# A change to a kernel

A Trainium2 kernel in raw Bass. Each change is traced through the code before it is run; then its result is given, and at the end why.

## The inputs

From the reference program:

~~~python
kernel_name = 'mk_adaln_d1_jaxref_r8_5b7c06'
~~~

The reference program's inputs, by name, type and shape:

~~~text
L0_attn_u: float32 [32, 256, 128]
L0_attn_pre_norm_w: float32 [128]
L0_attn_in_proj_w: float32 [384, 128]
L0_attn_short_w: float32 [384, 1, 3]
L0_attn_short_b: float32 [384]
L0_attn_log_poles: float32 [128, 16, 1]
L0_attn_residues: float32 [128, 16]
L0_attn_D_skip: float32 [128]
L0_attn_out_proj_w: float32 [128, 128]
L0_attn_post_norm_w: float32 [128]
L0_attn_l1_w: float32 [336, 128]
L0_attn_l2_w: float32 [336, 128]
L0_attn_l3_w: float32 [128, 336]
L0_ffn_gate_w: float32 [2, 128]
L0_ffn_w1: float32 [2, 128, 512]
L0_ffn_b1: float32 [2, 512]
L0_ffn_w2: float32 [2, 512, 128]
L0_ffn_b2: float32 [2, 128]
L0_ffn_sw1: float32 [128, 512]
L0_ffn_sb1: float32 [512]
L0_ffn_sw2: float32 [512, 128]
L0_ffn_sb2: float32 [128]
L0_c: float32 [32, 128]
L0_wmod: float32 [128, 768]
~~~

## The kernel

This version passes the check below. Parts that the changes do not touch are left out, as marked.

~~~python
from contextlib import ExitStack
import concourse.bass as bass
from concourse import mybir
F32 = mybir.dt.float32
F32R = mybir.dt.float32r
BF16 = mybir.dt.bfloat16
ALU = mybir.AluOpType
ACT = mybir.ActivationFunctionType
ds = bass.ds
P = 128
LN_EPS = 1e-5
RMS_EPS = 1e-6
TILES = 4
GT = TILES * P
def pack_columns(widths):
    at, out = 0, {}
    for name, w in widths:
        out[name] = (at, at + w)
        at += w
    return out, at
def setup_columns(batch, poles, length):
    return pack_columns([("cT", batch), ("residues", poles), ("log_poles", poles), ("d_skip", 1),
                         ("short_w", 9), ("short_b", 3), ("pre_w", 1), ("post_w", 1), ("gate", 2),
                         ("ident", P), ("time", length)])
def weight_columns(hidden):
    return pack_columns([("out", P), ("down", 3 * hidden), ("up_b", 3 * hidden // P)])
def split_columns(ff, hidden):
    return pack_columns([("l1", ff), ("l2", ff), ("up", 3 * hidden), ("gate", P)])
def adaln_block(nc, x, setup, wmod, win, weights, raw, l3w, rows, out, batch, length, poles, ff, hidden):
    TOK = batch * length
    NG = TOK // GT
    NT = TOK // P
    SEQ = GT // length
    FFC = 3
    FW = ff // FFC
    UP = 3 * hidden // P
    CG = 8
    NCG = P // CG
    PARTS = 3
    REG = PARTS * CG * NT
    HW = 3 * P
    SLOTS = 4
# ... lines 43 to 46 left out
    raw_w = split_w - P
    MOD = 7
    with ExitStack() as ctx:
        def sb(name, shape, dt=F32):
            return ctx.enter_context(nc.sbuf_tensor(name, shape, dt))
        def sem(name):
            return ctx.enter_context(nc.semaphore(name))
        bank = [ctx.enter_context(nc.psum_tensor(f"bank{i}", [P, 512], F32)) for i in range(8)]
        filt_dram = nc.dram_tensor("filter_parts", [P, PARTS * HW], BF16)
        mod_dram = nc.dram_tensor("modulation", [batch, MOD * P], F32)
# ... lines 57 to 60 left out
        w_lo = sb("w_lo", [P, split_w], F32R)
        res = sb("res", [P, TOK])
        x2T = sb("x2T", [P, TOK])
        xv = sb("xv", [P, NCG * REG], BF16)
        y_all = xv[:, :].bitcast(F32)
# ... lines 66 to 72 left out
        gate_diff = sb("gate_diff", [P, 1])
        with ExitStack() as early:
            def sb1(name, width, dt=F32):
                return early.enter_context(nc.sbuf_tensor(name, [P, width], dt))
# ... lines 77 to 83 left out
        hid = sb("hid", [P, UP * GT])
        mlp = sb("mlp", [FW, FFC * GT])
        yx, y2, yc, xin, ffo, cent2 = (sb(n, [P, GT]) for n in ("yx", "y2", "yc", "xin", "ffo", "cent2"))
        znorm = hn2 = yx
        zT, h2T, h2T1, h2T0 = ([sb(f"{n}_{h}", [P, GT], F32R) for h in ("hi", "lo")] for n in ("zT", "h2T", "h2T1", "h2T0"))
        mod3 = sb("mod3", [P, SEQ * 4 * P])
        modg = sb("modg", [P, SEQ * P])
        junk2 = sb("junk2", [P, GT], BF16)
        def C(name):
            return cst[:, sc[name][0]:sc[name][1]]
        def W(name):
            return w_sb[:, wc[name][0]:wc[name][1]]
        ident = C("ident")
        decay = [y_all[:, i * length:(i + 1) * length] for i in range(4)]
        filt = y_all[:, 4 * length:5 * length]
        filt_r = y_all[:, 5 * length:6 * length]
        filt_p = xv[:, 14 * length:14 * length + PARTS * HW]
        mod_at = 16 * length
        mod_sb = y_all[0:batch, mod_at:mod_at + MOD * P]
        bias2 = y_all[0:batch, mod_at + MOD * P:mod_at + (MOD + 3) * P]
        sign = y_all[0:batch, mod_at + (MOD + 3) * P:mod_at + (MOD + 5) * P]
        taps_row = y_all[:, mod_at + (MOD + 5) * P:mod_at + (MOD + 11) * P]
        win_sb = y_all[:, mod_at + (MOD + 11) * P:mod_at + (MOD + 14) * P]
        time = y_all[:, mod_at + (MOD + 14) * P:mod_at + (MOD + 14) * P + length]
        raw_sb = x2T[:, TOK - raw_w:TOK]
        wmod_sb = x2T[:, TOK - raw_w - 6 * P:TOK - raw_w]
        names = """setup_in time_in wmod_in win_in raw_in w_in x_in0 x_in1 rows_in mod_out filt_out silu mod_mm mod_a mod_b mod_c mod_ready
        half_set decay_done filt_acc filt_d filt_1 filt_2 filt_3 filt_ready win_scaled w_hi_s w_lo_s gate_set
        mod1_in bn1 mvar1 veps1 rstd1_s cent_s h_s sumsq1_s meps1 rms1_s hnorm_s trh hT_s z_s zx2_s acc_s x2_s tap1 conv_s
        xvT_s trx xv1_s rest_s xv2_s rest_free
        conv_mm y_act y_dve
        yc_s trY yx_s up_mm up_act up_dve outp y2_s sumsq2 meps2 rms2 znorm_s trZ zT_hi zT_lo l3_mm xu_g xu_s ag_s xn_s
        bn2 mvar2 veps2 rstd2_s cent2_s h2_s trH h2T_hi h2T_lo router x1_s x0_s down_mm down_free addb fin
        xin_in mod3_in modg_in stored""".split()
        S = {n: sem(n) for n in names}
        toep_in = [sem(f"toep_in{i}") for i in range(SLOTS)]
        passed = {str(e.engine): sem(f"passed{i}") for i, e in enumerate((nc.scalar, nc.vector, nc.gpsimd))}
        block = ctx.enter_context(nc.Block())
        x_tok = x.rearrange("(t p) c -> p t c", p=P)
        xin3 = xin[:, :].rearrange("p (t c) -> p t c", c=P)
        out_tok = out.rearrange("(t p) c -> p t c", p=P)
        res3 = res[:, :].rearrange("p (t c) -> p t c", c=P)
        def hold(engine, name, value):
            engine.wait_ge(S[name], value)
            engine.sem_inc(passed[str(engine.engine)], 1)
        def tok(s, j):
            return res[:, ds(s * GT + j * P, P)]
        def group(s):
            return res[:, ds(s * GT, GT)]
        def by_channel(ap):
            return ap.rearrange("p (j g c) -> p g c j", j=TILES, c=CG)
        def packed(ap):
            return ap.rearrange("p (g c j) -> p g c j", j=TILES, c=CG)
        def xv_part(n, s):
            v = xv[:, :].rearrange("p (g q) -> p g q", q=REG)[:, :, n * CG * NT:(n + 1) * CG * NT]
            return v.rearrange("p g (c t) -> p g c t", t=NT)[:, :, :, ds(s * TILES, TILES)]
        def y_group(s):
            v = y_all.rearrange("p (g q) -> p g q", q=REG // 2)[:, :, 0:CG * NT]
            return v.rearrange("p g (c t) -> p g c t", t=NT)[:, :, :, ds(s * TILES, TILES)]
        def mod_rows(first, count, s):
            v = mod_dram.ap()[ds(s * SEQ, SEQ), first * P:(first + count) * P]
            return bass.AP(tensor=v.tensor, offset=v.offset, ap=[[0, P]] + [list(d) for d in v.ap])
        def mod_tile(t, row, rows, b):
            at = (b * rows + row) * P
            return t[:, at:at + P]
        def per_sequence(t, row, rows):
            v = t[:, :].rearrange("p (b r c) -> p b r c", b=SEQ, r=rows)[:, :, row:row + 1, :]
            return v.to_broadcast([P, SEQ, TILES // SEQ, P])
        def tiles(ap):
            return ap.rearrange("p (b q c) -> p b q c", b=SEQ, c=P)
        P1_LAG = 4
        def phase1(engine, step):
            for s in range(P1_LAG):
                step(s, s % 2)
            with engine.Fori(P1_LAG // 2, NG // 2) as h:
                step(h * 2, 0, True)
                step(h * 2 + 1, 1, True)
            for s in range(NG, NG + P1_LAG):
                step(s, s % 2)
        def z_bank(n, odd_step, lag):
            return bank[(1, 5)[(odd_step + lag) % 2] + n]
        def has(s, g_lag, loop):
            return loop or 0 <= s - g_lag < NG
        def phase3(engine, step):
            step(0, True, False)
            with engine.Fori(1, NG) as s:
                step(s, True, True)
            step(NG, False, True)
        KS = UP + 2 * FFC
        UB = bank[4:8]
        def up_filled(s, k):
            return s * KS - UP + k + 1
        def up_emptied(s, k):
            return s * (KS // 2) - UP // 2 + k // 2 + 1
        @block.sync
        def _(sp):
            def row_copies(dst, first, count, partitions):
                src = bass.AP(tensor=rows.tensor, offset=first * P, ap=[[0, partitions], [1, count * P]])
                sp.dma_start(dst, src).then_inc(S["rows_in"], 16)
            sp.dma_start(cst[:, :], setup[:, 0:setup_w - length]).then_inc(S["setup_in"], 16)
            sp.dma_start(time, setup[:, setup_w - length:]).then_inc(S["time_in"], 16)
            sp.dma_start(wmod_sb, wmod).then_inc(S["wmod_in"], 16)
            row_copies(bias2, 0, 3, batch)
            row_copies(taps_row, 3, 6, P)
            sp.dma_start(win_sb, win).then_inc(S["win_in"], 16)
            sp.dma_start(res3[:, 0:P1_LAG * TILES, :], x_tok[:, 0:P1_LAG * TILES, :]).then_inc(S["x_in0"], 16)
            sp.dma_start(raw_sb, raw).then_inc(S["raw_in"], 16)
            sp.wait_ge(S["mod_ready"], 1)
            sp.dma_start(mod_dram.ap(), mod_sb).then_inc(S["mod_out"], 16)
            sp.wait_ge(S["mod_out"], 16)
            sp.dma_start(mod1[:, :], mod_rows(0, 2, 0)).then_inc(S["mod1_in"], 16)
            sp.dma_start(res3[:, P1_LAG * TILES:, :], x_tok[:, P1_LAG * TILES:, :]).then_inc(S["x_in1"], 16)
            sp.dma_start(w_sb[:, :], weights).then_inc(S["w_in"], 16)
            sp.dma_start(l3_sb[:, :], l3w).then_inc(S["w_in"], 16)
            sp.wait_ge(S["filt_ready"], 1)
            sp.dma_start(filt_dram.ap(), filt_p).then_inc(S["filt_out"], 16)
            sp.wait_ge(S["filt_out"], 16)
            def load_toeplitz(cg, slot):
                src = filt_dram.ap()[ds(cg * CG, CG), 0:1]
                rows = bass.AP(tensor=src.tensor, offset=src.offset, ap=[[1, P], [HW, CG * PARTS], [1, 2 * P]])
                dst = toep[:, slot * toep_w:(slot + 1) * toep_w].rearrange("p (r k) -> p r k", k=2 * P)
                sp.dma_start(dst, rows).then_inc(toep_in[slot], 16)
            for slot in range(SLOTS):
                load_toeplitz(slot, slot)
            def load_mod1(s):
                sp.wait_ge(S["h_s"], s)
                sp.dma_start(mod1[:, :], mod_rows(0, 2, s)).then_inc(S["mod1_in"], 16)
            with sp.Fori(1, NG) as s:
                load_mod1(s)
            with sp.Fori(1, NCG // SLOTS) as r:
                for slot in range(SLOTS):
                    sp.wait_ge(S["conv_mm"], (r - 1) * SLOTS + slot + 1)
                    load_toeplitz(r * SLOTS + slot, slot)
            sp.wait_ge(S["conv_mm"], NCG)
            sp.dma_start(xin3, x_tok[:, 0:TILES, :]).then_inc(S["xin_in"], 16)
            sp.dma_start(mod3[:, :], mod_rows(2, 4, 0)).then_inc(S["mod3_in"], 16)
            def step(s, mixer, ffn, last=False):
                if mixer and not last:
                    sp.wait_ge(S["xn_s"], s + 1)
                    sp.dma_start(xin3, x_tok[:, ds((s + 1) * TILES, TILES), :]).then_inc(S["xin_in"], 16)
                    sp.wait_ge(S["addb"], s + 1)
                    sp.dma_start(mod3[:, :], mod_rows(2, 4, s + 1)).then_inc(S["mod3_in"], 16)
                if ffn:
                    sp.wait_ge(S["fin"], s)
                    sp.dma_start(out_tok[:, ds((s - 1) * TILES, TILES), :], res3[:, ds((s - 1) * TILES, TILES), :]).then_inc(S["stored"], 16)
                if mixer:
                    if ffn:
                        sp.wait_ge(S["down_free"], s + 1)
                    sp.dma_start(modg[:, :], mod_rows(6, 1, s)).then_inc(S["modg_in"], 16)
            step(0, True, False)
            with sp.Fori(1, NG - 1) as s:
                step(s, True, True)
            step(NG - 1, True, True, last=True)
            step(NG, False, True)
            sp.wait_ge(S["stored"], 16 * NG)
        @block.scalar
        def _(act):
            act.wait_ge(S["setup_in"], 16)
            act.activation(silu_c[:, :], C("cT"), ACT.Silu).then_inc(S["silu"], 1)
            act.wait_ge(S["time_in"], 16)
            for n in range(poles):
                if n >= 4:
                    act.wait_ge(S["filt_acc"], n - 3)
                lp = C("log_poles")[:, n:n + 1]
                act.activation(decay[n % 4], time, ACT.Exp, scale=lp).then_inc(S["decay_done"], 1)
            act.wait_ge(S["raw_in"], 16)
            l12, ups = slice(0, 2 * ff), slice(2 * ff, raw_w)
            act.activation(w_hi[:, l12], raw_sb[:, l12], ACT.Copy, scale=C("post_w"))
            act.activation(w_hi[:, ups], raw_sb[:, ups], ACT.Copy)
            act.wait_ge(S["gate_set"], 1)
            act.activation(w_hi[:, raw_w:], ident, ACT.Identity, scale=0.0, bias=gate_diff[:, :]).then_inc(S["w_hi_s"], 1)
            def step(s, odd, loop=False):
                if has(s, 2, loop):
                    hold(act, "rms1_s", s - 1)
                    if has(s, 3, loop):
                        hold(act, "trh", s - 2)
                    for j in range(TILES):
                        i = act.activation(hnorm[:, j * P:(j + 1) * P], tok(s - 2, j), ACT.Copy, scale=rms[:, j:j + 1])
                    i.then_inc(S["hnorm_s"], 1)
                if has(s, 2, loop):
                    act.wait_ge(S["trh"], s - 1)
                    act.activation(hT[odd][:, :], bank[0][:, :], ACT.Copy).then_inc(S["hT_s"], 1)
                if has(s, 1, loop):
                    hold(act, "h_s", s)
                    for j in range(TILES):
                        i = act.activation(bank[7][:, j * P:(j + 1) * P], tok(s - 1, j), ACT.Square, accum_out=sumsq[:, j:j + 1])
                    i.then_inc(S["sumsq1_s"], 1)
                if has(s, 3, loop):
                    for n, (k, dst, scale) in enumerate(((1, acc1, C("short_w")[:, 5:6]), (2, accv, 1.0))):
                        hold(act, "z_s", (s - 3) * 2 + n + 1)
                        if has(s, 4, loop):
                            hold(act, "xvT_s", s - 3)
                        act.activation(dst[:, :], z_bank(n, odd, 3)[:, :], ACT.Identity, scale=scale,
                                       bias=C("short_b")[:, k:k + 1]).then_inc(S["acc_s"], 1)
                if has(s, 3, loop):
                    hold(act, "zx2_s", s - 2)
                    act.activation(x2T[:, ds((s - 3) * GT, GT)], bank[3][:, :], ACT.Identity,
                                   bias=C("short_b")[:, 0:1]).then_inc(S["x2_s"], 1)
                if has(s, 4, loop):
                    hold(act, "trx", s - 3)
                    act.activation(xv_part(0, s - 4), by_channel(bank[4][:, :]), ACT.Copy).then_inc(S["xv1_s"], 1)
            phase1(act, step)
            def put(cg, b):
                hold(act, "conv_mm", cg + 1)
                act.activation(y_all[:, ds(cg * (REG // 2), CG * NT)], bank[4 + b][:, :], ACT.Copy).then_inc(S["y_act"], 1)
            act.sem_inc(S["y_act"], 1)
            with act.Fori(0, NCG // SLOTS) as r:
                for b in range(0, SLOTS, 2):
                    put(r * SLOTS + b, b)
            def relu(s, k):
                act.wait_ge(S["up_mm"], up_filled(s, k))
                act.activation(hid[:, k * GT:(k + 1) * GT], UB[k % 4][:, :], ACT.Relu,
                               bias=W("up_b")[:, k:k + 1]).then_inc(S["up_act"], 1)
            def step3(s, mixer, ffn):
# ... lines 298 to 320 left out
                if mixer:
                    for n in range(FFC):
                        k = UP + 2 * n
                        act.wait_ge(S["up_mm"], up_filled(s, k))
                        act.activation(mlp[:, n * GT:(n + 1) * GT], UB[k % 4][0:FW, :], ACT.Gelu_apprx_tanh).then_inc(S["up_act"], 1)
                    act.wait_ge(S["trH"], s + 1)
                    act.activation(h2T[0][:, :], bank[1][:, :], ACT.Copy).then_inc(S["h2T_hi"], 1)
            phase3(act, step3)
        @block.vector
        def _(dve):
            dve.wait_ge(S["setup_in"], 16)
            dve.wait_ge(S["mod_mm"], 1)
            m = bank[5][0:batch, :]
            m2 = bank[6][0:batch, 0:2 * P]
            def row(n, count=1):
                return mod_sb[:, n * P:(n + count) * P]
            dve.wait_ge(S["rows_in"], 32)
            dve.tensor_scalar(row(0), m[:, P:2 * P], 1.0, None, ALU.add)
            dve.tensor_copy(row(1), m[:, 0:P])
            dve.tensor_scalar(row(3), m2[:, 0:P], 1.0, None, ALU.add)
            dve.tensor_copy(row(4), m[:, 3 * P:4 * P])
            dve.tensor_scalar(sign[:, 0:P], m[:, 2 * P:3 * P], 0.0, 2.0, ALU.is_ge, ALU.mult)
            dve.tensor_scalar(sign[:, P:2 * P], m2[:, P:2 * P], 0.0, 2.0, ALU.is_ge, ALU.mult)
            dve.tensor_copy(row(2), m[:, 2 * P:3 * P])
            dve.tensor_copy(row(6), m2[:, P:2 * P])
            dve.tensor_tensor(bias2[:, 0:P], bias2[:, 0:P], bias2[:, P:2 * P], ALU.add).then_inc(S["mod_a"], 1)
            dve.wait_ge(S["mod_a"], 1)
            dve.tensor_tensor(bias2[:, 0:P], bias2[:, 0:P], bias2[:, 2 * P:3 * P], ALU.add)
            dve.tensor_scalar(sign, sign, -1.0, None, ALU.add)
            for n in (2, 6):
                i = dve.scalar_tensor_tensor(row(n), row(n), -1.0, row(n), ALU.mult, ALU.max)
            i.then_inc(S["mod_b"], 1)
            dve.wait_ge(S["mod_b"], 1)
            for n, at_s in ((2, 0), (6, P)):
                i = dve.scalar_tensor_tensor(row(n), row(n), 0.25, sign[:, at_s:at_s + P], ALU.max, ALU.mult)
            i.then_inc(S["mod_c"], 1)
            dve.wait_ge(S["mod_c"], 1)
            dve.tensor_tensor(row(5), row(6), bias2[:, 0:P], ALU.mult).then_inc(S["mod_ready"], 1)
            for n in range(poles):
                dve.wait_ge(S["decay_done"], n + 1)
                r = C("residues")[:, n:n + 1]
                if n == 0:
                    dve.tensor_scalar(filt, decay[0], r, None, ALU.mult).then_inc(S["filt_acc"], 1)
                else:
                    dve.wait_ge(S["filt_acc"], n)
                    dve.scalar_tensor_tensor(filt, decay[n % 4], r, filt, ALU.mult, ALU.add).then_inc(S["filt_acc"], 1)
            dve.memset(filt_p, 0.0).then_inc(S["filt_d"], 1)
            dve.wait_ge(S["filt_acc"], poles)
            dve.tensor_tensor(filt[:, 0:1], filt[:, 0:1], C("d_skip"), ALU.add).then_inc(S["filt_d"], 1)
            dve.wait_ge(S["filt_d"], 2)
            taps = [filt_p[:, n * HW + P - 1:n * HW + P - 1 + length] for n in range(PARTS)]
            dve.tensor_copy(taps[0], filt).then_inc(S["filt_1"], 1)
            dve.wait_ge(S["filt_1"], 1)
            dve.tensor_tensor(filt_r, filt, taps[0], ALU.subtract).then_inc(S["filt_2"], 1)
            dve.wait_ge(S["filt_2"], 1)
            dve.tensor_copy(taps[1], filt_r).then_inc(S["filt_3"], 1)
            dve.wait_ge(S["filt_3"], 1)
            dve.tensor_tensor(taps[2], filt_r, taps[1], ALU.subtract).then_inc(S["filt_ready"], 1)
            dve.wait_ge(S["win_in"], 16)
            dve.tensor_scalar(win_x1[:, :], win_sb[:, P:2 * P], C("pre_w"), None, ALU.mult)
            for k in range(3):
                for n, at_w in enumerate((0, 2 * P)):
                    at = (3 * n + k) * P
                    i = dve.scalar_tensor_tensor(win_taps[:, at:at + P], win_sb[:, at_w:at_w + P], C("pre_w"), taps_row[:, at:at + P],
                                                 ALU.mult, ALU.mult)
            i.then_inc(S["win_scaled"], 1)
            dve.tensor_tensor(gate_diff[:, :], C("gate")[:, 1:2], C("gate")[:, 0:1], ALU.subtract).then_inc(S["gate_set"], 1)
            dve.wait_ge(S["w_hi_s"], 1)
            high = w_hi[:, :].bitcast(F32)
            dve.scalar_tensor_tensor(w_lo[:, 0:2 * ff], raw_sb[:, 0:2 * ff], C("post_w"), high[:, 0:2 * ff], ALU.mult, ALU.subtract)
            dve.tensor_tensor(w_lo[:, 2 * ff:raw_w], raw_sb[:, 2 * ff:], high[:, 2 * ff:raw_w], ALU.subtract)
            dve.scalar_tensor_tensor(w_lo[:, raw_w:], high[:, raw_w:], -1.0, gate_diff[:, :].to_broadcast([P, P]),
                                     ALU.mult, ALU.add).then_inc(S["w_lo_s"], 1)
            dve.wait_ge(S["mod_out"], 16)
            dve.wait_ge(S["filt_out"], 16)
            def normalise(s, dst, cent, rows, scale_row, shift_row, tag, rstd_tag):
                for j in range(TILES):
                    i = dve.scalar_tensor_tensor(cent(j), tok(s, j), mv[:, 2 * j:2 * j + 1],
                                                 mod_tile(rows, scale_row[0], scale_row[1], j * P // length),
                                                 ALU.subtract, ALU.mult)
                i.then_inc(S[tag], 1)
                dve.wait_ge(S[tag], s + 1)
                dve.wait_ge(S[rstd_tag], s + 1)
                for j in range(TILES):
                    i = dve.scalar_tensor_tensor(dst(j), cent(j), rstd[:, j:j + 1],
                                                 mod_tile(rows, shift_row[0], shift_row[1], j * P // length),
                                                 ALU.mult, ALU.add)
                return i
            def statistics(s, bn, mvar):
                for j in range(TILES):
                    i = dve.bn_stats(stats[:, 6 * j:6 * j + 6], tok(s, j))
                i.then_inc(S[bn], 1)
                hold(dve, bn, s + 1)
                for j in range(TILES):
                    i = dve.bn_aggr(mv[:, 2 * j:2 * j + 2], stats[:, 6 * j:6 * j + 6])
                i.then_inc(S[mvar], 1)
                dve.wait_ge(S[mvar], s + 1)
            def step(s, odd, loop=False):
                if has(s, 0, loop):
                    dve.wait_ge(S["x_in0"], 16)
                    if loop:
                        dve.wait_ge(S["x_in1"], 16)
                    statistics(s, "bn1", "mvar1")
                if has(s, 3, loop):
                    def tap(lag):
                        v = acc1[:, :].rearrange("p (b t) -> p b t", t=length)[:, :, lag:length]
                        z = z_bank(0, odd, 3)[:, :].rearrange("p (b t) -> p b t", t=length)[:, :, 0:length - lag]
                        return dve.scalar_tensor_tensor(v, z, C("short_w")[:, 5 - lag:6 - lag], v, ALU.mult, ALU.add)
                    dve.wait_ge(S["acc_s"], (s - 3) * 2 + 1)
                    tap(1).then_inc(S["tap1"], 1)
                    dve.wait_ge(S["tap1"], s - 2)
                    tap(2).then_inc(S["conv_s"], 1)
                if has(s, 4, loop):
                    dve.wait_ge(S["xv1_s"], s - 3)
                    dve.wait_ge(S["rest_free"], s - 3)
                    dve.tensor_tensor(packed(rest[:, :]), by_channel(bank[4][:, :]), xv_part(0, s - 4),
                                      ALU.subtract).then_inc(S["rest_s"], 1)
                if has(s, 0, loop):
                    dve.wait_ge(S["mod1_in"], (s + 1) * 16)
                    normalise(s, lambda j: tok(s, j), lambda j: tok(s, j), mod1, (0, 2), (1, 2), "cent_s", "rstd1_s").then_inc(S["h_s"], 1)
            dve.sem_inc(S["rest_s"], 1)
            phase1(dve, step)
            def put(cg, b):
                dve.wait_ge(S["conv_mm"], cg + 1)
                dve.tensor_copy(y_all[:, ds(cg * (REG // 2), CG * NT)], bank[4 + b][:, :]).then_inc(S["y_dve"], 1)
            dve.sem_inc(S["y_dve"], 1)
            with dve.Fori(0, NCG // SLOTS) as r:
                for b in range(1, SLOTS, 2):
                    put(r * SLOTS + b, b)
            def relu(s, k):
                dve.wait_ge(S["up_mm"], up_filled(s, k))
                dve.tensor_scalar(hid[:, k * GT:(k + 1) * GT], UB[k % 4][:, :], W("up_b")[:, k:k + 1], 0.0,
                                  ALU.add, ALU.max).then_inc(S["up_dve"], 1)
            def low_part(parts, src, done):
                dve.tensor_tensor(parts[1][:, :], src, parts[0][:, :].bitcast(F32), ALU.subtract).then_inc(S[done], 1)
            def step3(s, mixer, ffn):
                if mixer:
                    dve.wait_ge(S["trY"], s + 1)
                    dve.tensor_tensor(yx[:, :], bank[0][:, :], x2T[:, ds(s * GT, GT)], ALU.mult).then_inc(S["yx_s"], 1)
                if ffn:
                    dve.wait_ge(S["router"], s)
# ... lines 462 to 465 left out
                if mixer:
                    dve.wait_ge(S["outp"], s + 1)
                    dve.tensor_tensor(y2[:, :], bank[2][:, :], group(s), ALU.add).then_inc(S["y2_s"], 1)
                if ffn:
                    for k in (3, 5, 7, 9):
# ... lines 471 to 476 left out
                if mixer:
                    for n in range(FFC):
# ... lines 479 to 481 left out
                        m = mlp[:, n * GT:(n + 1) * GT]
                        dve.tensor_tensor(m, UB[k % 4][0:FW, :], m, ALU.mult).then_inc(S["up_dve"], 1)
                    dve.wait_ge(S["l3_mm"], s + 1)
                    dve.wait_ge(S["xu_s"], s + 1)
                    dve.tensor_tensor(tiles(y2[:, :]), tiles(bank[2][:, :]), per_sequence(mod3, 0, 4), ALU.mult).then_inc(S["ag_s"], 1)
                    dve.wait_ge(S["ag_s"], s + 1)
                    dve.tensor_tensor(group(s), y2[:, :], xin[:, :], ALU.add).then_inc(S["xn_s"], 1)
                    hold(dve, "xn_s", s + 1)
                    statistics(s, "bn2", "mvar2")
                    normalise(s, lambda j: hn2[:, j * P:(j + 1) * P], lambda j: cent2[:, j * P:(j + 1) * P], mod3, (1, 4), (2, 4), "cent2_s", "rstd2_s").then_inc(S["h2_s"], 1)
                if mixer:
                    dve.wait_ge(S["h2T_hi"], s + 1)
                    low_part(h2T, bank[1][:, :], "h2T_lo")
                if ffn:
                    dve.wait_ge(S["down_mm"], s)
                    dve.wait_ge(S["modg_in"], s * 16)
                    dve.tensor_tensor(tiles(ffo[:, :]), tiles(bank[3][:, :]), per_sequence(modg, 0, 1), ALU.mult).then_inc(S["down_free"], 1)
            dve.sem_inc(S["down_free"], 1)
            phase3(dve, step3)
        @block.gpsimd
        def _(pool):
            pool.sem_inc(S["rest_free"], 1)
            pool.memset(half[:, :], -0.5).then_inc(S["half_set"], 1)
            pool.wait_ge(S["half_set"], 1)
            pool.wait_ge(S["mod_out"], 16)
            def inverse_root(dst, src, mul, eps, mid, done, n):
                pool.tensor_scalar(dst, src, mul, eps, ALU.mult, ALU.add).then_inc(S[mid], 1)
                pool.wait_ge(S[mid], n)
                pool.tensor_tensor(dst, dst, half[:, :], ALU.pow).then_inc(S[done], 1)
            var = mv[:, :].rearrange("p (j k) -> p j k", k=2)[:, :, 1]
            def step(s, odd, loop=False):
                if has(s, 0, loop):
                    hold(pool, "mvar1", s + 1)
                    if has(s, 1, loop):
                        hold(pool, "h_s", s)
                    inverse_root(rstd[:, :], var, 1.0, LN_EPS, "veps1", "rstd1_s", s + 1)
                if has(s, 1, loop):
                    hold(pool, "sumsq1_s", s)
                    if has(s, 2, loop):
                        hold(pool, "hnorm_s", s - 1)
                    inverse_root(rms[:, :], sumsq[:, :], 1.0 / P, RMS_EPS, "meps1", "rms1_s", s)
                if has(s, 3, loop):
                    pool.wait_ge(S["conv_s"], s - 2)
                    pool.wait_ge(S["acc_s"], (s - 2) * 2)
                    if has(s, 4, loop):
                        pool.wait_ge(S["trx"], s - 3)
                    a, v, dst = (t[:, :].rearrange("p (j t) -> p j t", t=P) for t in (acc1, accv, xvT))
                    pool.tensor_tensor(dst[:, :, ::-1], a, v, ALU.mult).then_inc(S["xvT_s"], 1)
                if has(s, 4, loop):
                    pool.wait_ge(S["rest_s"], s - 2)
                    pool.tensor_copy(xv_part(1, s - 4), packed(rest[:, :])).then_inc(S["xv2_s"], 1)
                    pool.wait_ge(S["xv2_s"], s - 3)
                    pool.tensor_tensor(xv_part(2, s - 4), packed(rest[:, :]), xv_part(1, s - 4), ALU.subtract).then_inc(S["rest_free"], 1)
            phase1(pool, step)
            def copy_y(s):
                pool.tensor_copy(by_channel(yc[:, :]), y_group(s)).then_inc(S["yc_s"], 1)
# ... lines 538 to 540 left out
            def finish(g):
                pool.wait_ge(S["down_free"], g + 2)
                pool.wait_ge(S["addb"], g + 1)
                pool.tensor_tensor(group(g), group(g), ffo[:, :], ALU.add).then_inc(S["fin"], 1)
            def step3(s, mixer, ffn, done=False, last=False):
                if ffn:
                    pool.wait_ge(S["x1_s"], s)
# ... lines 548 to 552 left out
                if mixer:
# ... lines 554 to 556 left out
                    pool.wait_ge(S["xin_in"], (s + 1) * 16)
                    pool.tensor_tensor(tiles(cent2[:, :]), tiles(y2[:, :]), per_sequence(mod3, 0, 4), ALU.mult).then_inc(S["xu_g"], 1)
                    pool.wait_ge(S["xu_g"], s + 1)
                    pool.tensor_tensor(xin[:, :], xin[:, :], cent2[:, :], ALU.add).then_inc(S["xu_s"], 1)
                    if not last:
                        pool.wait_ge(S["trY"], s + 1)
# ... lines 563 to 577 left out
        def _(pe):
            pe.wait_ge(S["silu"], 1)
            pe.wait_ge(S["wmod_in"], 16)
            pe.matmul(bank[5][0:batch, :], silu_c[:, :], wmod_sb[:, 0:512], start=True, stop=True)
            pe.matmul(bank[6][0:batch, 0:256], silu_c[:, :], wmod_sb[:, 512:768], start=True, stop=True).then_inc(S["mod_mm"], 1)
            pe.wait_ge(S["win_scaled"], 1)
            def transposes(dst, src):
                for j in range(TILES):
                    i = pe.transpose(dst[:, j * P:(j + 1) * P], src[:, j * P:(j + 1) * P], ident)
                return i
            def by_sequence(ap):
                return ap.rearrange("p (b t) -> p b t", t=length)
            def with_taps(dst, h, first):
                for lag in range(3):
                    at = (first + 2 - lag) * P
                    i = pe.matmul(by_sequence(dst[:, :])[:, :, lag:], win_taps[:, at:at + P],
                                  by_sequence(h[:, :])[:, :, 0:length - lag], start=lag == 0, stop=lag == 2,
                                  skip_group_check=True)
                return i
            def step(s, odd, loop=False):
                if has(s, 2, loop):
                    pe.wait_ge(S["hnorm_s"], s - 1)
                    if has(s, 3, loop):
                        pe.wait_ge(S["hT_s"], s - 2)
                    transposes(bank[0], hnorm).then_inc(S["trh"], 1)
                if has(s, 4, loop):
                    pe.wait_ge(S["xvT_s"], s - 3)
                    pe.wait_ge(S["rest_s"], s - 3)
                    transposes(bank[4], xvT).then_inc(S["trx"], 1)
                if has(s, 3, loop):
                    if has(s, 4, loop):
                        pe.wait_ge(S["x2_s"], s - 3)
                    with_taps(bank[3], hT[1 - odd], 0).then_inc(S["zx2_s"], 1)
                if has(s, 2, loop):
                    pe.wait_ge(S["hT_s"], s - 1)
                    if has(s, 4, loop):
                        pe.wait_ge(S["conv_s"], s - 3)
                    pe.matmul(z_bank(0, odd, 2)[:, :], win_x1[:, :], hT[odd][:, :], start=True, stop=True).then_inc(S["z_s"], 1)
                    if has(s, 4, loop):
                        pe.wait_ge(S["acc_s"], (s - 3) * 2)
                    with_taps(z_bank(1, odd, 2), hT[odd], 3).then_inc(S["z_s"], 1)
            phase1(pe, step)
            pe.wait_ge(S["rest_free"], NG + 1)
            with pe.Fori(0, NCG // SLOTS) as r:
                for slot in range(SLOTS):
                    pe.wait_ge(toep_in[slot], (r + 1) * 16)
                    if slot % 2 == 0:
                        pe.wait_ge(S["y_act"], r * 2 + slot // 2 + 1)
                    else:
                        pe.wait_ge(S["y_dve"], r * 2 + slot // 2 + 1)
                    dst = bank[4 + slot][:, :].rearrange("p (c b h) -> p c b h", c=CG, h=2)
                    for c in range(CG):
                        T = toep[:, slot * toep_w + c * PARTS * 2 * P:slot * toep_w + (c + 1) * PARTS * 2 * P]
# ... lines 631 to 642 left out
                    i.then_inc(S["conv_mm"], 1)
            pe.wait_ge(S["w_lo_s"], 1)
            pe.wait_ge(S["w_in"], 32)
            def up_free(s, k):
                before = (s, k - 4) if k >= 4 else (s - 1, KS - 2 + k if k < 2 else KS - 6 + k)
                if isinstance(s, int) and s == 0 and k - 4 < UP:
                    return
                pe.wait_ge(S["up_act" if k % 2 == 0 else "up_dve"], up_emptied(*before))
            def split_matmul(dst, column, width, src):
                for w, x, first, last in ((w_hi, src[0], True, False), (w_hi, src[1], False, False), (w_lo, src[0], False, True)):
                    i = pe.matmul(dst, w[:, column:column + width], x[:, :], start=first, stop=last)
                return i
            def up(s, k, src):
                up_free(s, k)
                split_matmul(UB[k % 4][:, :], fc["up"][0] + k * P, P, src).then_inc(S["up_mm"], 1)
            def down(tile, chunks, done=False):
                for n in chunks:
                    i = pe.matmul(bank[3][:, tile * P:(tile + 1) * P], hid[:, n * GT + tile * P:n * GT + (tile + 1) * P],
                                  W("down")[:, n * P:(n + 1) * P], start=n == 0, stop=n == UP - 1)
                if done:
                    i.then_inc(S["down_mm"], 1)
            def step3(s, mixer, ffn):
# ... lines 665 to 667 left out
                if ffn:
                    pe.wait_ge(S["h2T_hi"], s)
                    pe.wait_ge(S["h2T_lo"], s)
                    split_matmul(bank[2][:, :], fc["gate"][0], P, h2T).then_inc(S["router"], 1)
                    for k in range(0, 3):
                        up(s, k, h2T)
# ... lines 674 to 726 left out
def kernel(**inputs):
# ... lines 728 to 732 left out
    batch, length, d = u.shape
    poles, ff, hidden = a["attn_residues"].shape[1], a["attn_l1_w"].shape[0], a["ffn_sw1"].shape[1]
    f = np.float32
    def chunks(w, rows):
        return w.reshape(-1, rows, w.shape[-1]).transpose(1, 0, 2).reshape(rows, -1)
# ... lines 738 to 741 left out
        np.broadcast_to(np.arange(length, dtype=f), (d, length))], axis=1)
# ... lines 743 to 755 left out
    aps = {k: nc.dram_tensor(k, v.shape, mybir.dt.from_np(v.dtype), kind="ExternalInput").ap() for k, v in arrays.items()}
    out = nc.dram_tensor("out", (batch * length, d), F32, kind="ExternalOutput").ap()
# ... lines 758 to 762 left out
~~~

## The check

Each version is built for the chip and then run in the instruction-level simulator with its race detector on. The run must end, and the outputs must be finite and agree with the reference within bounds. A version can fail by a data race, a semaphore race, a deadlock, NaN or inf, wrong values, a read of memory that it has not written, or a refusal by the build. The simulator fills memory that was never written with NaN and refuses most reads of bytes that still belong to an earlier tile.

## Change 1, to the kernel above

~~~diff
--- before.py
+++ after.py
@@ -94,21 +94,24 @@
         def W(name):
             return w_sb[:, wc[name][0]:wc[name][1]]
         ident = C("ident")
-        decay = [y_all[:, i * length:(i + 1) * length] for i in range(4)]
-        filt = y_all[:, 4 * length:5 * length]
-        filt_r = y_all[:, 5 * length:6 * length]
-        filt_p = xv[:, 14 * length:14 * length + PARTS * HW]
-        mod_at = 16 * length
+        P1_LAG = 4
+        DECAYS = 8
+        wmod_at = TOK - raw_w - 6 * P
+        filt_at = wmod_at - (DECAYS + 3) * length - PARTS * HW // 2
+        decay = [x2T[:, filt_at + i * length:filt_at + (i + 1) * length] for i in range(DECAYS)]
+        filt, filt_r, time = (x2T[:, filt_at + i * length:filt_at + (i + 1) * length] for i in range(DECAYS, DECAYS + 3))
+        filt_p = x2T[:, wmod_at - PARTS * HW // 2:wmod_at].bitcast(BF16)
+        assert filt_at >= GT
+        mod_at = 0
         mod_sb = y_all[0:batch, mod_at:mod_at + MOD * P]
         bias2 = y_all[0:batch, mod_at + MOD * P:mod_at + (MOD + 3) * P]
         sign = y_all[0:batch, mod_at + (MOD + 3) * P:mod_at + (MOD + 5) * P]
         taps_row = y_all[:, mod_at + (MOD + 5) * P:mod_at + (MOD + 11) * P]
         win_sb = y_all[:, mod_at + (MOD + 11) * P:mod_at + (MOD + 14) * P]
-        time = y_all[:, mod_at + (MOD + 14) * P:mod_at + (MOD + 14) * P + length]
         raw_sb = x2T[:, TOK - raw_w:TOK]
         wmod_sb = x2T[:, TOK - raw_w - 6 * P:TOK - raw_w]
         names = """setup_in time_in wmod_in win_in raw_in w_in x_in0 x_in1 rows_in mod_out filt_out silu mod_mm mod_a mod_b mod_c mod_ready
-        half_set decay_done filt_acc filt_d filt_1 filt_2 filt_3 filt_ready win_scaled w_hi_s w_lo_s gate_set
+        half_set decay_done filt_acc filt_zero filt_d filt_1 filt_2 filt_3 filt_ready win_scaled w_hi_s w_lo_s gate_set
         mod1_in bn1 mvar1 veps1 rstd1_s cent_s h_s sumsq1_s meps1 rms1_s hnorm_s trh hT_s z_s zx2_s acc_s x2_s tap1 conv_s
         xvT_s trx xv1_s rest_s xv2_s rest_free
         conv_mm y_act y_dve
@@ -151,10 +154,11 @@
             return v.to_broadcast([P, SEQ, TILES // SEQ, P])
         def tiles(ap):
             return ap.rearrange("p (b q c) -> p b q c", b=SEQ, c=P)
-        P1_LAG = 4
-        def phase1(engine, step):
+        def phase1(engine, step, setup_part=None):
             for s in range(P1_LAG):
                 step(s, s % 2)
+                if setup_part:
+                    setup_part(s)
             with engine.Fori(P1_LAG // 2, NG // 2) as h:
                 step(h * 2, 0, True)
                 step(h * 2 + 1, 1, True)
@@ -181,8 +185,8 @@
                 src = bass.AP(tensor=rows.tensor, offset=first * P, ap=[[0, partitions], [1, count * P]])
                 sp.dma_start(dst, src).then_inc(S["rows_in"], 16)
             sp.dma_start(cst[:, :], setup[:, 0:setup_w - length]).then_inc(S["setup_in"], 16)
+            sp.dma_start(wmod_sb, wmod).then_inc(S["wmod_in"], 16)
             sp.dma_start(time, setup[:, setup_w - length:]).then_inc(S["time_in"], 16)
-            sp.dma_start(wmod_sb, wmod).then_inc(S["wmod_in"], 16)
             row_copies(bias2, 0, 3, batch)
             row_copies(taps_row, 3, 6, P)
             sp.dma_start(win_sb, win).then_inc(S["win_in"], 16)
@@ -192,11 +196,21 @@
             sp.dma_start(mod_dram.ap(), mod_sb).then_inc(S["mod_out"], 16)
             sp.wait_ge(S["mod_out"], 16)
             sp.dma_start(mod1[:, :], mod_rows(0, 2, 0)).then_inc(S["mod1_in"], 16)
-            sp.dma_start(res3[:, P1_LAG * TILES:, :], x_tok[:, P1_LAG * TILES:, :]).then_inc(S["x_in1"], 16)
+            def load_x(first, end):
+                tiles_of = slice(first * TILES, end * TILES)
+                sp.dma_start(res3[:, tiles_of, :], x_tok[:, tiles_of, :]).then_inc(S["x_in1"], 16)
+            def load_mod1(s):
+                sp.wait_ge(S["h_s"], s)
+                sp.dma_start(mod1[:, :], mod_rows(0, 2, s)).then_inc(S["mod1_in"], 16)
+            load_x(P1_LAG, 2 * P1_LAG)
+            load_mod1(1)
+            load_x(2 * P1_LAG, NG)
+            load_mod1(2)
             sp.dma_start(w_sb[:, :], weights).then_inc(S["w_in"], 16)
             sp.dma_start(l3_sb[:, :], l3w).then_inc(S["w_in"], 16)
             sp.wait_ge(S["filt_ready"], 1)
             sp.dma_start(filt_dram.ap(), filt_p).then_inc(S["filt_out"], 16)
+            load_mod1(3)
             sp.wait_ge(S["filt_out"], 16)
             def load_toeplitz(cg, slot):
                 src = filt_dram.ap()[ds(cg * CG, CG), 0:1]
@@ -204,11 +218,9 @@
                 dst = toep[:, slot * toep_w:(slot + 1) * toep_w].rearrange("p (r k) -> p r k", k=2 * P)
                 sp.dma_start(dst, rows).then_inc(toep_in[slot], 16)
             for slot in range(SLOTS):
+                load_mod1(P1_LAG + slot)
                 load_toeplitz(slot, slot)
-            def load_mod1(s):
-                sp.wait_ge(S["h_s"], s)
-                sp.dma_start(mod1[:, :], mod_rows(0, 2, s)).then_inc(S["mod1_in"], 16)
-            with sp.Fori(1, NG) as s:
+            with sp.Fori(P1_LAG + SLOTS, NG) as s:
                 load_mod1(s)
             with sp.Fori(1, NCG // SLOTS) as r:
                 for slot in range(SLOTS):
@@ -242,10 +254,10 @@
             act.activation(silu_c[:, :], C("cT"), ACT.Silu).then_inc(S["silu"], 1)
             act.wait_ge(S["time_in"], 16)
             for n in range(poles):
-                if n >= 4:
-                    act.wait_ge(S["filt_acc"], n - 3)
+                if n >= DECAYS:
+                    act.wait_ge(S["filt_acc"], n - DECAYS + 1)
                 lp = C("log_poles")[:, n:n + 1]
-                act.activation(decay[n % 4], time, ACT.Exp, scale=lp).then_inc(S["decay_done"], 1)
+                act.activation(decay[n % DECAYS], time, ACT.Exp, scale=lp).then_inc(S["decay_done"], 1)
             act.wait_ge(S["raw_in"], 16)
             l12, ups = slice(0, 2 * ff), slice(2 * ff, raw_w)
             act.activation(w_hi[:, l12], raw_sb[:, l12], ACT.Copy, scale=C("post_w"))
@@ -282,7 +294,13 @@
                 if has(s, 4, loop):
                     hold(act, "trx", s - 3)
                     act.activation(xv_part(0, s - 4), by_channel(bank[4][:, :]), ACT.Copy).then_inc(S["xv1_s"], 1)
-            phase1(act, step)
+            def setup_part(s):
+                if s == P1_LAG - 1:
+                    act.wait_ge(S["mod_out"], 16)
+                    act.wait_ge(S["filt_out"], 16)
+                    act.wait_ge(S["win_scaled"], 1)
+                    act.wait_ge(S["w_lo_s"], 1)
+            phase1(act, step, setup_part)
             def put(cg, b):
                 hold(act, "conv_mm", cg + 1)
                 act.activation(y_all[:, ds(cg * (REG // 2), CG * NT)], bank[4 + b][:, :], ACT.Copy).then_inc(S["y_act"], 1)
@@ -329,6 +347,7 @@
         @block.vector
         def _(dve):
             dve.wait_ge(S["setup_in"], 16)
+            dve.tensor_tensor(gate_diff[:, :], C("gate")[:, 1:2], C("gate")[:, 0:1], ALU.subtract).then_inc(S["gate_set"], 1)
             dve.wait_ge(S["mod_mm"], 1)
             m = bank[5][0:batch, :]
             m2 = bank[6][0:batch, 0:2 * P]
@@ -363,36 +382,37 @@
                     dve.tensor_scalar(filt, decay[0], r, None, ALU.mult).then_inc(S["filt_acc"], 1)
                 else:
                     dve.wait_ge(S["filt_acc"], n)
-                    dve.scalar_tensor_tensor(filt, decay[n % 4], r, filt, ALU.mult, ALU.add).then_inc(S["filt_acc"], 1)
-            dve.memset(filt_p, 0.0).then_inc(S["filt_d"], 1)
+                    dve.scalar_tensor_tensor(filt, decay[n % DECAYS], r, filt, ALU.mult, ALU.add).then_inc(S["filt_acc"], 1)
             dve.wait_ge(S["filt_acc"], poles)
             dve.tensor_tensor(filt[:, 0:1], filt[:, 0:1], C("d_skip"), ALU.add).then_inc(S["filt_d"], 1)
-            dve.wait_ge(S["filt_d"], 2)
-            taps = [filt_p[:, n * HW + P - 1:n * HW + P - 1 + length] for n in range(PARTS)]
-            dve.tensor_copy(taps[0], filt).then_inc(S["filt_1"], 1)
-            dve.wait_ge(S["filt_1"], 1)
-            dve.tensor_tensor(filt_r, filt, taps[0], ALU.subtract).then_inc(S["filt_2"], 1)
-            dve.wait_ge(S["filt_2"], 1)
-            dve.tensor_copy(taps[1], filt_r).then_inc(S["filt_3"], 1)
-            dve.wait_ge(S["filt_3"], 1)
-            dve.tensor_tensor(taps[2], filt_r, taps[1], ALU.subtract).then_inc(S["filt_ready"], 1)
-            dve.wait_ge(S["win_in"], 16)
-            dve.tensor_scalar(win_x1[:, :], win_sb[:, P:2 * P], C("pre_w"), None, ALU.mult)
-            for k in range(3):
-                for n, at_w in enumerate((0, 2 * P)):
-                    at = (3 * n + k) * P
-                    i = dve.scalar_tensor_tensor(win_taps[:, at:at + P], win_sb[:, at_w:at_w + P], C("pre_w"), taps_row[:, at:at + P],
-                                                 ALU.mult, ALU.mult)
-            i.then_inc(S["win_scaled"], 1)
-            dve.tensor_tensor(gate_diff[:, :], C("gate")[:, 1:2], C("gate")[:, 0:1], ALU.subtract).then_inc(S["gate_set"], 1)
-            dve.wait_ge(S["w_hi_s"], 1)
+            def scale_win():
+                dve.wait_ge(S["win_in"], 16)
+                dve.wait_ge(S["rows_in"], 32)
+                dve.tensor_scalar(win_x1[:, :], win_sb[:, P:2 * P], C("pre_w"), None, ALU.mult)
+                for k in range(3):
+                    for n, at_w in enumerate((0, 2 * P)):
+                        at = (3 * n + k) * P
+                        i = dve.scalar_tensor_tensor(win_taps[:, at:at + P], win_sb[:, at_w:at_w + P], C("pre_w"), taps_row[:, at:at + P],
+                                                     ALU.mult, ALU.mult)
+                i.then_inc(S["win_scaled"], 1)
+            def split_filter():
+                taps = [filt_p[:, n * HW + P - 1:n * HW + P - 1 + length] for n in range(PARTS)]
+                dve.wait_ge(S["filt_zero"], 1)
+                dve.wait_ge(S["filt_d"], 1)
+                dve.tensor_copy(taps[0], filt).then_inc(S["filt_1"], 1)
+                dve.wait_ge(S["filt_1"], 1)
+                dve.tensor_tensor(filt_r, filt, taps[0], ALU.subtract).then_inc(S["filt_2"], 1)
+                dve.wait_ge(S["filt_2"], 1)
+                dve.tensor_copy(taps[1], filt_r).then_inc(S["filt_3"], 1)
+                dve.wait_ge(S["filt_3"], 1)
+                dve.tensor_tensor(taps[2], filt_r, taps[1], ALU.subtract).then_inc(S["filt_ready"], 1)
             high = w_hi[:, :].bitcast(F32)
-            dve.scalar_tensor_tensor(w_lo[:, 0:2 * ff], raw_sb[:, 0:2 * ff], C("post_w"), high[:, 0:2 * ff], ALU.mult, ALU.subtract)
-            dve.tensor_tensor(w_lo[:, 2 * ff:raw_w], raw_sb[:, 2 * ff:], high[:, 2 * ff:raw_w], ALU.subtract)
-            dve.scalar_tensor_tensor(w_lo[:, raw_w:], high[:, raw_w:], -1.0, gate_diff[:, :].to_broadcast([P, P]),
-                                     ALU.mult, ALU.add).then_inc(S["w_lo_s"], 1)
-            dve.wait_ge(S["mod_out"], 16)
-            dve.wait_ge(S["filt_out"], 16)
+            def split_mlp_weights():
+                dve.wait_ge(S["w_hi_s"], 1)
+                dve.scalar_tensor_tensor(w_lo[:, 0:2 * ff], raw_sb[:, 0:2 * ff], C("post_w"), high[:, 0:2 * ff], ALU.mult, ALU.subtract)
+                dve.scalar_tensor_tensor(w_lo[:, raw_w:], high[:, raw_w:], -1.0, gate_diff[:, :].to_broadcast([P, P]), ALU.mult, ALU.add)
+            def split_ffn_weights():
+                dve.tensor_tensor(w_lo[:, 2 * ff:raw_w], raw_sb[:, 2 * ff:], high[:, 2 * ff:raw_w], ALU.subtract).then_inc(S["w_lo_s"], 1)
             def normalise(s, dst, cent, rows, scale_row, shift_row, tag, rstd_tag):
                 for j in range(TILES):
                     i = dve.scalar_tensor_tensor(cent(j), tok(s, j), mv[:, 2 * j:2 * j + 1],
@@ -439,7 +459,7 @@
                     dve.wait_ge(S["mod1_in"], (s + 1) * 16)
                     normalise(s, lambda j: tok(s, j), lambda j: tok(s, j), mod1, (0, 2), (1, 2), "cent_s", "rstd1_s").then_inc(S["h_s"], 1)
             dve.sem_inc(S["rest_s"], 1)
-            phase1(dve, step)
+            phase1(dve, step, lambda s: (scale_win, split_filter, split_mlp_weights, split_ffn_weights)[s]())
             def put(cg, b):
                 dve.wait_ge(S["conv_mm"], cg + 1)
                 dve.tensor_copy(y_all[:, ds(cg * (REG // 2), CG * NT)], bank[4 + b][:, :]).then_inc(S["y_dve"], 1)
@@ -501,6 +521,7 @@
         @block.gpsimd
         def _(pool):
             pool.sem_inc(S["rest_free"], 1)
+            pool.memset(filt_p, 0.0).then_inc(S["filt_zero"], 1)
             pool.memset(half[:, :], -0.5).then_inc(S["half_set"], 1)
             pool.wait_ge(S["half_set"], 1)
             pool.wait_ge(S["mod_out"], 16)
~~~

### Trace

1. Hunks in diff order.
- Constants: `DECAYS = 8`; `decay`, `filt`, `filt_r`, `time` and `filt_p` move from `y_all`/`xv` into `x2T` below `wmod_sb`; `mod_at` becomes 0; `filt_zero` is added.
- `phase1` takes `setup_part`, called after each of the prologue steps 0..3.
- sync: `wmod` is loaded before `time`. The single `x_in1` load becomes `load_x(4, 8)` and `load_x(8, NG)`. `load_mod1(1..7)` are interleaved by hand, and the Fori starts at 8.
- scalar: ring of 8 decays; waits on `mod_out`, `filt_out`, `win_scaled`, `w_lo_s` after step 3.
- vector: `gate_diff` is computed early; the memset is removed; four setup functions run after steps 0..3; the waits on `mod_out` and `filt_out` are removed.
- gpsimd: memset of `filt_p`, incrementing `filt_zero`.

2. Sizes. `by_channel` and the convolution's `p (c b h)` with `c=CG`, `h=2` over 512 columns give 64 = 32·2, so batch 32 and length 256 fit the text (`HW` = 384, taps from 127 to 383). Then TOK = 8192, NG = 16, SEQ = 2. `assert filt_at >= GT` guards the lower end. No new allocation is made apart from one semaphore.

3. Does `x2T` get overwritten while setup data lives there? Act writes `x2T[:, ds((s - 3) * GT, GT)]`. At s = 3 that is columns 0..511, below `filt_at`. At s = 4 it is 512..1023, after `setup_part(3)`. `filt_out` covers `filt_p`, and through `filt_ready` covers `filt`, `filt_r` and `decay`. `w_lo_s` covers `raw_sb`; `mod_out` follows `mod_ready`, which follows `mod_mm`, so `wmod_sb` is finished. Those four waits close it.

4. Does `y_all` lose `win_sb`, `taps_row` or `mod_sb`? The first writer is act's `xv_part(0, 0)` at step 4, after `win_scaled` and `mod_out`. Pool's `xv_part(1, 0)` waits `rest_s` ≥ 2, whose increment at DVE step 4 follows `xv1_s`, itself after act's waits. Ordered.

5. Who zeroes `filt_p`? Pool's memset, a bfloat16 view of SBUF, which GpSimd may write. `split_filter` waits `filt_zero` ≥ 1 and `filt_d` ≥ 1 before its copies. `filt_d` now has one increment and is waited at 1. The later chain filt_1, filt_2, filt_3 is intact. Closed.

6. `gate_diff` is read by DVE in `split_mlp_weights`. The write precedes `gate_set`; act waits that and raises `w_hi_s`, which DVE waits. Ordered. `w_lo_s` rides on the last of the three `w_lo` instructions, in DVE's strict FIFO.

7. Deadlock? sync: `load_mod1(1)` needs `h_s` 1, from DVE step 0, which needs `mod1_in` 16, `x_in0` and `rstd1_s` 1; pool supplies the last after `mod_out`. `load_mod1(2)` needs `h_s` 2, from step 1 with `mod1_in` 32. Then `filt_ready` comes from `split_filter` after step 1, with no further need of sync. `load_mod1(3)` needs `h_s` 3, from step 2 with `mod1_in` 48. `load_mod1(4)` needs `h_s` 4: step 3 needs `w_hi_s` (act, before its phase 1) and `acc_s` 1 (act step 3, before `setup_part`). PE gets `win_scaled` after DVE step 0, and act steps 0 and 1 need nothing from PE. Act's wait on `w_lo_s` is met after DVE step 3. Loads 5, 6, 7 follow DVE steps 4, 5, 6. No cycle.

8. PSUM banks 5 and 6: DVE reads the modulation before `win_scaled`, and PE starts phase 1 after it. Act's early square goes to bank 7 alone. No conflict.

9. Semaphore `x_in1`: how many increments, and who waits for what? `load_x(4, 8)` adds 16 and `load_x(8, 16)` adds another 16, both by `.then_inc(S["x_in1"], 16)`. Between them sync waits only `h_s` ≥ 1, which DVE's step 0 gives from `x_in0` data. Nothing waits for the first load to finish before the second is issued, so both can be in flight.

10. The only printed consumer is unchanged: `if loop: dve.wait_ge(S["x_in1"], 16)`. At step 4 the count can reach 16 as, say, 10 engine completions of the first load and 6 of the second. The Trainium skill's DMA page says just this: two DMAs in flight sharing one semaphore let a wait pass before the earlier has fully landed, and completion is not FIFO per issuing engine. So the step 4 wait can be met by different increments.

11. Could something else order it? DVE also waits `mod1_in` ≥ 80 at step 4, from a later DMA on the same queue, but that wait comes after the one on `x_in1`. At s = 8 `statistics` reads `tok(8, 0)`, columns 4096 on, which belong to the second load; the wait is still 16, and no printed line waits for 32. So at steps 8 to 15 the `x_in1` wait does not count the second load. In the old code one load with 16 covered all of them. `rows_in` and `w_in` also take two DMAs each, but are waited at the full 32.

12. Partly left out: kernel, step3; an unseen wait there would come after phase 1 and would not help step 4.

13. Weighing: memory moves, deadlock and operands close. What remains is `x_in1`: two unordered DMA increments against a wait for 16, first met at DVE step 4. The first fault met is the wait that either load's increments can satisfy. The forecast is a semaphore race.

Verdict before the run: it fails with a semaphore race (chance of passing: 8 in 100).

### Result

The version failed with a semaphore race.

~~~text
SemaphoreRace: DVE (I-3218) waits for semaphore $107 x_in1 >= 16, which can be met by SP (I-64) (incremented it to 16) and also by SP (I-67) (incremented it to 32): on hardware the wait may pass after either.
~~~

## Trying a fix

Steps 9 and 10 found this fault: SP I-64 (to 16) and I-67 (to 32) are the two `load_x` loads, and DVE I-3218 waits for 16. A repair can count both; waiting for 32 also covers step 11's reads. The other shared load counts, `rows_in` and `w_in`, already do.

~~~diff
--- before.py
+++ after.py
@@ -440,5 +440,5 @@
                     dve.wait_ge(S["x_in0"], 16)
                     if loop:
-                        dve.wait_ge(S["x_in1"], 16)
+                        dve.wait_ge(S["x_in1"], 32)
                     statistics(s, "bn1", "mvar1")
                 if has(s, 3, loop):
~~~

Both loads add 16, so 32 is reached only when both have landed, and no later increment of `x_in1` exists. The second load is issued after `h_s` reaches 1, which DVE step 0 supplies without `x_in1`, so the larger wait closes no cycle. The split loads, early decay ring and interleaved setup all stay. The remaining risk is a second fault in the moved buffers or in left-out lines; the printed waits appear to order them. Chance of passing: 87 in 100.

The patched version passed the check.

The run confirms that a wait for the full total of `x_in1` removes the race, and that the rest of the change passes this check; the patched version was not run on a chip. This cures the fault. The loop trips for steps 4 to 7 now also wait for the second load, whose data is first read at step 8. Every hunk of change 1 stays, though none was tested alone.

## Why change 1 failed

A semaphore shared by DMAs in flight can reach a partial target before the earlier load has landed, because each DMA raises it in parts as its engines finish. The rule is on the Trainium skill's DMA page. On that semaphore, only the sum of all the increments says that both loads are complete.

Before the change, a single load of everything past `P1_LAG * TILES` made the only increment of `x_in1`, so 16 meant that all of it had landed.

On a chip. Not run.

The trace in hindsight. Steps 9 and 10 decided it, and both hold. Step 11's reads, from column 4096 on, were not reported separately; the patched version covers them with the same wait. That version keeps the buffer moves, the `filt_zero` memset and the interleaved `load_mod1` calls, so its pass bears out the order found in steps 3 to 8 for this check only. The sizes in step 2 were derived from the printed shapes, and step 12 set the left-out lines aside without leaning on them.

To carry over. When one DMA load is split into several, count the increments each semaphore now receives and recheck every wait on it: give loads in flight together separate semaphores, or wait for the full total before any of their data is read.
